# A change to a kernel

A Trainium2 kernel in raw Bass. Each change is traced through the code before it is run; then its result is given, and at the end why.

## The inputs

From the reference program:

~~~python
kernel_name = 'mk_gnn_preln_d1_gnn_r8_6d69e6'
~~~

The reference program's inputs, by name, type and shape:

~~~text
x: float32 [6250, 64]
src: int32 [200000]
dst: int32 [200000]
edge_attr_8: float32 [200000, 8]
L0_gnn_pp_W1: float32 [64, 64]
L0_gnn_pp_b1: float32 [64]
L0_gnn_pp_W2: float32 [64, 64]
L0_gnn_pp_b2: float32 [64]
L0_gnn_pi_W1: float32 [128, 64]
L0_gnn_pi_b1: float32 [64]
L0_gnn_pi_W2: float32 [64, 64]
L0_gnn_pi_b2: float32 [64]
L0_gnn_pi_W3: float32 [64, 512]
L0_gnn_ii_W1: float32 [64, 64]
L0_gnn_ii_b1: float32 [64]
L0_gnn_ii_W2: float32 [64, 64]
L0_gnn_ii_b2: float32 [64]
~~~

## The kernel

This version passes the check below. Parts that the changes do not touch are left out, as marked.

~~~python
from contextlib import ExitStack
import numpy as np
import concourse.bass as bass
from concourse import mybir
def program(nc, x, src, dst, edge_attr, pp_W1, pp_b1, pp_W2, pp_b2, pi_W1, pi_b1, pi_W2, pi_b2, pi_W3,
            ii_W1, ii_b1, ii_W2, ii_b2, out, u_tab, v_tab, loc_tab):
    f32, i32, u32, bf16 = mybir.dt.float32, mybir.dt.int32, mybir.dt.uint32, mybir.dt.bfloat16
    ALU, ACT, AX = mybir.AluOpType, mybir.ActivationFunctionType, mybir.AxisListType
    N, D = x.shape
    E, NB = edge_attr.shape
    P = 128
    EPS = 1e-5
    NPP = 50
    NP = N // NPP
    PAIRS = NPP // 2
    CHUNKS = [(q, min(4, PAIRS - q)) for q in range(0, PAIRS, 4)]
    NC = len(CHUNKS)
    HALF = 24
    X_CUTS = [0, 8, 24, 50]
    ON_ACT = (5, 6)
    SHARES = (slice(0, 112), slice(112, NP))
    TILES = 4
    GE = P * TILES
    FULL = E // GE
    PART = (E - FULL * GE) // TILES
    NG = FULL + 1
    RB = 4
    RQ = -(-NG // RB)
    W = P // 3
    BW = 512
    NBLK = -(-N // BW)
    F = NB * D
    FC = F // P
    NBT = TILES * NB
    QT = P // TILES
    UR = 8
    VR = 4
    HR = 4
    BR = 8
    BT = 4
    PIECE = 16
    PIECES = -(-FULL // PIECE)
    LD = 8
    UN = UR
    EARLY = N // 5 * 4
    EPP, LPP = EARLY // NP, (N - EARLY) // NP
    SLICE = 7
    BATCHES = -(-EPP // SLICE)
    LATE_G = NG - 33
    Y_STEP = LATE_G + 6
    LOOP_END = Y_STEP // UN * UN
    TURN = NG - 4
    assert EPP * NP == EARLY and LPP * NP == N - EARLY and LPP == 10 and Y_STEP + 4 * BATCHES < NG + 4
    assert NP * NPP == N and PART * TILES + FULL * GE == E and F == FC * P and NG <= PIECE * PIECES
    assert 3 * NB <= QT == 32 and UN % BR == 0 and 2 * D == P and RQ <= P
    ctx = ExitStack()
    with ctx:
        def sb(name, shape, dt=f32):
            return ctx.enter_context(nc.sbuf_tensor(name, shape, dt))
        def sem(name):
            return ctx.enter_context(nc.semaphore(name))
        def sems(name, n):
            return [sem(f"{name}{i}") for i in range(n)]
        x_sb = sb("x_sb", [NP, NPP * D])
        basis = sb("basis", [P, NG * NBT])
        src_e = sb("src_e", [P, NG * TILES], i32)
        loc_e = sb("loc_e", [P, NG * TILES])
        dst_e = loc_e[:, :].bitcast(i32)
        base_row = sb("base_row", [1, NG], i32)
        acc_all = sb("acc_all", [P, NBLK * BW])
        acc = acc_all[0:D + 1, :]
        ident = sb("ident", [P, P])
        ident_b = sb("ident_b", [P, P], bf16)
        iota_f = sb("iota_f", [P, BW])
        iota_i = sb("iota_i", [P, 2], i32)
        iota_p = sb("iota_p", [P, 3])
        iota_8 = sb("iota_8", [P, 1])
        spread = sb("spread", [P, NB, D], bf16)
        g_sb = sb("g_sb", [P, FC, D])
        w_out = sb("w_out", [D + 1, D])
        z_bias = sb("z_bias", [P, 1])
        s_bias = sb("s_bias", [P, 1])
        fast = sb("fast", [1, 1], i32)
        u_rows = sb("u_rows", [P, UR, TILES, D])
        v_win = sb("v_win", [3 * W, VR, D], bf16)
        loc_bc = sb("loc_bc", [P, VR, GE], bf16)
        hot_t = sb("hot_t", [3 * W, 2, GE], bf16)
        hot = sb("hot", [P, HR, TILES, W])
        st_sb = sb("st_sb", [P, 2, GE])
        b_parts = sb("b_parts", [P, 2 * PIECE, TILES, QT], bf16)
        b_rest = sb("b_rest", [P, PIECE, TILES, NB])
        bt_sb = sb("bt_sb", [P, BR, P], bf16)
        o_sb = sb("o_sb", [P, 2, FC, GE])
        tt_sb = sb("tt_sb", [P, 2, 2 * P])
        t_sb = sb("t_sb", [P, 2, TILES, D + 1])
# ... lines 96 to 103 left out
        b1col = sb("b1col", [P, 1])
        p2 = sb("p2", [D, D])
        iw1 = sb("iw1", [D, D])
        wraw = sb("wraw", [D, 3, D])
        w3 = sb("w3", [D, D * NB])
        wt = sb("wt", [D, 3, D])
        a12 = sb("a12", [D, 2, D])
        w3t = sb("w3t", [D, F])
        b2col = sb("b2col", [D, 1])
        pb1col = sb("pb1col", [D, 1])
        b2row = sb("b2row", [1, D])
        uvw = sb("uvw", [P, 2, P])
        stats = sb("stats", [NP, 7, NPP])
        rowst = sb("rowst", [RQ, 5, RB])
        span1 = sb("span1", [1, 2])
        ones1 = sb("ones1", [1, P])
        zero1 = sb("zero1", [P, 1])
        dst_raw = sb("dst_raw", [RQ, RB, GE], i32)
        loc_rows = sb("loc_rows", [RQ, RB, TILES, P], bf16)
        a_t = acc_all[:, 0:PAIRS * NP]
        def v_part(c):
            start = PAIRS * NP + 12 * D * c if c < 4 else 12 * D * (c - 4)
            return acc_all[0:NP, start:start + 3 * D * CHUNKS[c][1]].bitcast(bf16).rearrange(
                "p (i w d) -> p i w d", w=3, d=D)
        h_t = st_sb[:, :, 0:4 * NP]
        u_out = basis[0:NP, 8 * PIECE * NBT:8 * PIECE * NBT + NPP * D].rearrange("p (i d) -> p i d", d=D)
        v_rest = loc_bc[0:NP].rearrange("p r e -> p (r e)").bitcast(f32).rearrange("p (r i d) -> p r i d", r=2, d=D)
        node_area = o_sb[0:NP, :, :, :].rearrange("p a c e -> p (a c e)")
        xn = node_area[:, 0:NPP * D].rearrange("p (i d) -> p i d", d=D)
        bn = node_area[:, NPP * D:NPP * (D + 6)].rearrange("p (i s) -> p i s", s=6)
        spread_ps = ctx.enter_context(nc.psum_tensor("spread_ps", [P, TILES, FC * P], f32))
        bank = [spread_ps[:, i, :] for i in range(TILES)] + [
            ctx.enter_context(nc.psum_tensor(f"bank{i}", [P, 512], f32))[:, :] for i in range(TILES, 8)]
        s_ps = [bank[4][:, 0:2 * P], bank[5][:, 0:2 * P]]
        z_ps, t_ps = bank[6][:, 0:2 * P], bank[6][:, 2 * P:2 * P + TILES * D]
        seg_ps = bank[7][0:D + 1, 0:W]
        y_area = bank[7][0:NP, D:D + SLICE * D]
        blk_ps = bank[7][0:D + 1, :]
        x_in = sems("x_in", len(X_CUTS) - 1)
        w1_in = sem("w1_in")
        w2_in = sem("w2_in")
        weights_in = sem("weights_in")
        padded = sem("padded")
        consts = sem("consts")
        rows_in = sem("rows_in")
        first = sem("first")
        var_made = sem("var_made")
        sq_done = sem("sq_done")
        scales = sem("scales")
        normed_v = sem("normed_v")
        normed_a = sem("normed_a")
        wprep_pe = sem("wprep_pe")
        wprep_act = sem("wprep_act")
        made = sem("made")
        ht_ps_ready = sem("ht_ps_ready")
        ht_ready = sem("ht_ready")
        a_ps_ready = sem("a_ps_ready")
        a_ready = sem("a_ready")
        u_ps_ready = sem("u_ps_ready")
        u_ready = sem("u_ready")
        u_stored = sem("u_stored")
        v_ps_ready = sem("v_ps_ready")
        v_first = sem("v_first")
        v_rested = sem("v_rested")
        v_second = sem("v_second")
        v_ready = sem("v_ready")
        v_stored = sem("v_stored")
        rows_done = sem("rows_done")
        loc_made = sem("loc_made")
        loc_stored = sem("loc_stored")
        starts_ps = sem("starts_ps")
        flag_ready = sem("flag_ready")
        base_read = sem("base_read")
        loc_ps = sem("loc_ps")
        acc_zero = sem("acc_zero")
        held = sem("held")
        ld = sems("ld", LD)
        last_in = sem("last_in")
        cols_in = sem("cols_in")
        u_in = sems("u_in", UR)
        v_in = sems("v_in", VR)
        loc_in = sems("loc_in", VR)
        part1 = sem("part1_")
        part1r = sem("part1r")
        part2 = sem("part2_")
        part3 = sem("part3_")
        loc_ready = sem("loc_ready")
        hot_t_ready = sem("hot_t_ready")
        hot_ready = sem("hot_ready")
        s_ready = sem("s_ready")
        st_ready = sem("st_ready")
        turned = sem("turned")
        spread_ready = sem("spread_ready")
        o_ready = sem("o_ready")
        z_ready = sem("z_ready")
        tt_ready = sem("tt_ready")
        t_ps_ready = sem("t_ps_ready")
        t_ready = sem("t_ready")
        seg_ready = sem("seg_ready")
        acc_done = sem("acc_done")
        g_idx = sem("g_idx")
        g_rows = sem("g_rows")
        g_s = sem("g_s")
        g_ps = sem("g_ps")
        g_turned = sem("g_turned")
        g_st = sem("g_st")
        g_spread = sem("g_spread")
        g_o = sem("g_o")
        g_z = sem("g_z")
        g_tt = sem("g_tt")
        g_tps = sem("g_tps")
        g_t = sem("g_t")
        g_hot = sem("g_hot")
        g_seg = sem("g_seg")
        acc_ready = sem("acc_ready")
        y_ps = sem("y_ps")
        y_ready = sem("y_ready")
        x_again = sem("x_again")
        stored = sem("stored")
        block = ctx.enter_context(nc.Block())
        def nodes_of(c):
            q0, n = CHUNKS[c]
            return slice(2 * q0, 2 * (q0 + n)), 2 * n
        def ld_count(k):
            return 32 * (k // LD + 1)
        N_WEIGHTS = 8
        STEPS = range(NG + 5)
        def slices_of(b):
            return range(SLICE * b, min(SLICE * b + SLICE, EPP))
        def has(g):
            return 0 <= g < NG
        def store_late(eng, b, some):
            cols = slice(b * LPP // 2 * D, (b + 1) * LPP // 2 * D)
            ol = out[EARLY:N, :].rearrange("(p i) d -> p (i d)", i=LPP)
            eng.dma_start(ol[some, cols], x_sb[some, EPP * D:][:, cols]).then_inc(stored, 16)
        @block.sync
        def _(sp):
            xv = x.rearrange("(p i) d -> p (i d)", i=NPP)
            for k, (lo, hi) in enumerate(zip(X_CUTS, X_CUTS[1:])):
                for some in SHARES:
                    sp.dma_start(x_sb[some, lo * D:hi * D], xv[some, lo * D:hi * D]).then_inc(x_in[k], 16)
            edges = edge_attr[0:FULL * GE, :].rearrange("(g p j) b -> p g (j b)", p=P, j=TILES)
            bv = basis[:, :].rearrange("p (g f) -> p g f", f=NBT)
            ids = lambda of: of[0:FULL * GE].rearrange("(g p j) -> p g j", p=P, j=TILES)
            src_to = src_e[:, :].rearrange("p (g j) -> p g j", j=TILES)
            dst_to = dst_e.rearrange("p (g j) -> p g j", j=TILES)
            rest = lambda of: of[FULL * GE:E].rearrange("(p j) -> p j", j=TILES)
            def cut_of(k):
                return slice(k * PIECE, min((k + 1) * PIECE, FULL))
            def load_src(k):
                sp.dma_start(src_to[:, cut_of(k), :], ids(src)[:, cut_of(k), :]).then_inc(ld[k % LD], 16)
            def load_basis(k):
                sp.dma_start(bv[:, cut_of(k), :], edges[:, cut_of(k), :]).then_inc(ld[k % LD], 16)
            def load_last():
                sp.dma_start(src_e[0:PART, FULL * TILES:], rest(src)).then_inc(last_in, 16)
                sp.dma_start(basis[0:PART, FULL * NBT:], edge_attr[FULL * GE:E, :].rearrange(
                    "(p j) b -> p (j b)", j=TILES)).then_inc(last_in, 16)
            col = lambda v: v.rearrange("(p a) -> p a", a=1)
            row = lambda v: v.rearrange("(a d) -> a d", a=1)
            twice = lambda v: v.rearrange("(a p c) -> a p c", a=1, c=1).to_broadcast([2, D, 1])
            for dest, source in [
                (b2col[:], col(pp_b2)), (pb1col[:], col(pi_b1)), (b2row[:], row(pi_b2)), (w3[:], pi_W3),
# ... lines 266 to 269 left out
            whole = (RB - 1) * RQ
            sp.dma_start(dst_raw[:, 0:RB - 1, :], dst[0:whole * GE].rearrange(
                "(b q e) -> q b e", b=RB - 1, e=GE)).then_inc(rows_in, 16)
            sp.dma_start(dst_raw[0:FULL - whole, RB - 1, :], dst[whole * GE:FULL * GE].rearrange(
                "(q e) -> q e", e=GE)).then_inc(rows_in, 16)
            sp.dma_start(dst_raw[FULL - whole:FULL - whole + 1, RB - 1, 0:E - FULL * GE],
                         dst[FULL * GE:E].rearrange("(q e) -> q e", q=1)).then_inc(rows_in, 16)
            load_basis(0)
            load_src(0)
# ... lines 279 to 304 left out
            def load_x():
                sides = [(0, EPP, x[0:EARLY, :]), (EPP, NPP, x[EARLY:N, :])]
                for lo, hi, of in sides:
                    for some in SHARES:
                        sp.dma_start(x_sb[some, lo * D:hi * D], of.rearrange("(p i) d -> p (i d)", i=hi - lo)[some, :]
                                     ).then_inc(x_again, 16)
            oe = out[0:EARLY, :].rearrange("(p i) d -> p (i d)", i=EPP)
            def store_early(lo, hi):
                cols = slice(lo * D, hi * D)
                for some in SHARES:
                    sp.dma_start(oe[some, cols], x_sb[some, cols]).then_inc(stored, 16)
            def store_rest():
                sp.wait_ge(y_ready, BATCHES)
                store_early(4 * SLICE, EPP)
                for b in range(2):
                    sp.wait_ge(y_ready, BATCHES + b + 1)
                    store_late(sp, b, SHARES[0])
                sp.wait_ge(stored, 128)
            with sp.If(is_fast):
                store_v()
                for n in range(NG):
                    if has(n):
                        g = n
                        k = g // PIECE + 2
                        if g % PIECE == 0 and k < PIECES:
                            if k >= LD:
                                sp.wait_ge(part1, k - LD + 1)
# ... lines 332 to 337 left out
                        if g == NG - 6:
                            sp.wait_ge(y_ready, 4)
                            store_early(0, 4 * SLICE)
                        start = sp.value_load(base_row[0:1, g:g + 1], min_val=0, max_val=N - W)
                        if g >= VR:
                            sp.wait_ge(hot_t_ready, g - VR + 1)
                        sp.dma_start(loc_bc[0:3 * W, g % VR, :], loc_tab[g:g + 1, :].to_broadcast(
                            [3 * W, GE])).then_inc(loc_in[g % VR], 16)
                        if g >= VR:
                            sp.wait_ge(s_ready, g - VR + 1)
                        sp.dma_start(v_win[:, g % VR, :], v_tab[bass.ds(start, W), :, :].rearrange("n w d -> w n d")
                                     ).then_inc(v_in[g % VR], 16)
                store_rest()
            with sp.Else():
# ... lines 352 to 366 left out
        def _(pool):
            nc.gpsimd.memset(w1[:], 0.0)
            nc.gpsimd.memset(dst_raw[:, RB - 1, :], N)
            pool.drain().then_inc(padded, 1)
            nc.gpsimd.memset(ident[:], 0.0)
            pool.drain()
# ... lines 373 to 377 left out
            nc.gpsimd.iota(iota_i[:, 0:1], pattern=[[0, 1]], base=0, channel_multiplier=1)
            pool.drain().then_inc(consts, 1)
            nc.gpsimd.iota(iota_f[:], pattern=[[1, BW]], base=0, channel_multiplier=0,
                           allow_small_or_imprecise_dtypes=True)
# ... lines 382 to 385 left out
            nc.gpsimd.memset(dst_e[:, FULL * TILES:], N)
            pool.drain().then_inc(consts, 1)
            pool.wait_ge(flag_ready, 1)
            is_fast = pool.value_load(fast[0:1, 0:1], min_val=0, max_val=1)
# ... lines 390 to 422 left out
        def _(act):
# ... lines 424 to 433 left out
            def root(h):
                i = (slice(0, HALF), slice(HALF, NPP))[h]
                act.wait_ge(var_made, h + 1)
                nc.scalar.activation(stats[:, 4, i], stats[:, 3, i], ACT.Sqrt).then_inc(sq_done, 1)
            def norm(c, h):
                act.wait_ge(scales, h + 1)
                i, n = nodes_of(c)
                for k in range(i.start, i.stop):
                    last = nc.scalar.activation(xn[:, k, :], x3[:, k, :], ACT.Identity, bias=stats[:, 6, k:k + 1],
                                                scale=stats[:, 5, k:k + 1])
                last.then_inc(normed_a, 1)
            def relu(c):
                n = CHUNKS[c][1] * NP
                act.wait_ge(ht_ps_ready, c + 1)
                if c >= 2:
                    act.wait_ge(a_ps_ready, c - 1)
                nc.scalar.activation(h_t[:, c % 2, 0:n], bank[c % 2][:, 0:n], ACT.Relu).then_inc(ht_ready, 1)
            def tanh(c):
                q0, n = CHUNKS[c]
                act.wait_ge(a_ps_ready, c + 1)
                nc.scalar.activation(a_t[:, q0 * NP:(q0 + n) * NP], bank[2 + c % 2][:, 0:n * NP], ACT.Tanh,
                                     bias=b1col[:, 0:1]).then_inc(a_ready, 1)
# ... lines 456 to 480 left out
            def v_one(c):
                n = 2 * CHUNKS[c][1]
                act.wait_ge(v_ps_ready, c + 1)
                nc.scalar.copy(v_part(c)[:, :, 0, :],
                               bank[c % 4][0:NP, 0:n * D].rearrange("p (i d) -> p i d", d=D)).then_inc(v_first, 1)
            def v_two(c):
                n = 2 * CHUNKS[c][1]
                act.wait_ge(v_rested, c + 1)
                nc.scalar.copy(v_part(c)[:, :, 1, :], v_rest[:, c % 2, 0:n, :]).then_inc(v_second, 1)
            def places(b):
                return nc.scalar.activation(loc_rows[:, b, :, :].rearrange("q a (j e) -> q a j e", j=TILES),
                                            dst_raw[:, b, :].rearrange("q (a e j) -> q a j e", a=TILES, j=TILES),
                                            ACT.Identity, bias=rowst[:, 4, b:b + 1])
            act.wait_ge(rows_done, 1)
            for c in range(NC + 1):
# ... lines 496 to 501 left out
                if c == RB - 1:
                    act.drain().then_inc(loc_made, 1)
                if c == 1:
                    act.wait_ge(wprep_pe, 4)
# ... lines 506 to 511 left out
            act.wait_ge(v_stored, 32 * NC)
            nc.scalar.copy(acc, zero1[0:D + 1, 0:1].to_broadcast([D + 1, NBLK * BW])).then_inc(acc_zero, 1)
            act.wait_ge(flag_ready, 1)
            is_fast = act.value_load(fast[0:1, 0:1], min_val=0, max_val=1)
            def tanh_z(r):
                return nc.scalar.activation(tt_sb[:, r, :], z_ps, ACT.Tanh, bias=z_bias[:, 0:1])
            def copy_t(r):
                return nc.scalar.copy(t_sb[:, r, :, 0:D].rearrange("p (h q) c -> p q h c", h=2),
                                      t_ps.rearrange("p (q h c) -> p q h c", q=2, h=2))
            def copy_st(r):
                tiles = st_sb[:, r, :].rearrange("p (a q j e) -> p j q a e", a=TILES, q=2, j=2)
                for j in range(2):
                    part = slice(j * D, (j + 1) * D)
                    for h in range(2):
                        last = nc.scalar.activation(tiles[h * D:(h + 1) * D, j], s_ps[r][part].rearrange(
                            "p (q a e) -> p q a e", q=2, a=TILES), ACT.Identity, bias=s_bias[part, 0:1])
                return last
            def make_s(n):
                act.wait_ge(s_ready, n + 1)
                if has(n - 2):
                    act.wait_ge(o_ready, n - 1)
                copy_st(n % 2).then_inc(st_ready, 1)
            def make_t(g):
                act.wait_ge(z_ready, g + 1)
                if g >= 2:
                    act.wait_ge(t_ps_ready, g - 1)
                tanh_z(g % 2).then_inc(tt_ready, 1)
                act.wait_ge(t_ps_ready, g + 1)
                if g >= 2:
                    act.wait_ge(seg_ready, g - 1)
                copy_t(g % 2).then_inc(t_ready, 1)
            def store_rest():
                for b in range(2):
                    act.wait_ge(y_ready, BATCHES + b + 1)
                    store_late(act, b, SHARES[1])
# ... lines 547 to 555 left out
            with act.Else():
                with act.Fori(0, NG) as g:
                    act.wait_ge(g_ps, g + 1)
                    copy_st(0)
                    act.drain().then_inc(g_st, 1)
                    act.wait_ge(g_z, g + 1)
                    tanh_z(0).then_inc(g_tt, 1)
# ... lines 563 to 566 left out
        def _(dve):
            x3 = x_sb[:, :].rearrange("p (i d) -> p i d", d=D)
            def bn_stats(i):
                for k in i:
                    last = nc.vector.bn_stats(bn[:, k, :], x3[:, k, :])
                return last
            def variance(h):
# ... lines 574 to 583 left out
                nc.vector.tensor_tensor(stats[:, 3, i], stats[:, 2, i], stats[:, 1, i], ALU.add).then_inc(var_made, 1)
                nc.vector.tensor_scalar(stats[:, 0, i], stats[:, 0, i], 0.5, None, ALU.mult)
            def scale(h):
                i = (slice(0, HALF), slice(HALF, NPP))[h]
                dve.wait_ge(sq_done, h + 1)
                nc.vector.reciprocal(stats[:, 5, i], stats[:, 4, i])
                dve.drain()
                nc.vector.scalar_tensor_tensor(out=stats[:, 6, i], in0=stats[:, 0, i], scalar=-1.0,
                                               in1=stats[:, 5, i], op0=ALU.mult, op1=ALU.mult).then_inc(scales, 1)
            def norm(c):
                i, n = nodes_of(c)
                wide = [NP, n, D]
                nc.vector.tensor_tensor(xn[:, i, :], x3[:, i, :], stats[:, 0, i].unsqueeze(2).to_broadcast(wide),
                                        ALU.subtract)
                dve.drain()
                nc.vector.tensor_tensor(xn[:, i, :], xn[:, i, :], stats[:, 5, i].unsqueeze(2).to_broadcast(wide),
                                        ALU.mult).then_inc(normed_v, 1)
            def u_copy(c):
                i, n = nodes_of(c)
                dve.wait_ge(u_ps_ready, c + 1)
                nc.vector.tensor_copy(u_out[:, i, :], bank[4 + c % 2][0:NP, 0:n * D].rearrange(
                    "p (i d) -> p i d", d=D)).then_inc(u_ready, 1)
            dve.wait_ge(x_in[0], 32)
# ... lines 607 to 622 left out
            nc.vector.tensor_copy(ident_b[:], ident[:])
            nc.vector.tensor_copy(iota_p[:, 0:1], iota_i[:, 0:1])
            nc.vector.tensor_scalar(iota_i[:, 1:2], iota_i[:, 0:1], NB - 1, None, ALU.bitwise_and)
            dve.drain()
            for k in (1, 2):
                nc.vector.tensor_scalar(iota_p[:, k:k + 1], iota_p[:, 0:1], float(k * W), float(W), ALU.is_ge,
                                        ALU.mult)
            nc.vector.tensor_copy(iota_8[:], iota_i[:, 1:2])
            dve.drain()
            nc.vector.tensor_tensor(iota_p[:, 1:2], iota_p[:, 1:2], iota_p[:, 2:3], ALU.add)
            u_copy(0)
            dve.wait_ge(rows_in, 48)
            nc.vector.tensor_reduce(out=rowst[:, 0, :], in_=dst_raw[:], axis=AX.X, op=ALU.min)
            dve.drain()
            nc.vector.tensor_scalar(rowst[:, 2, :], rowst[:, 0, :], float(N - W), None, ALU.min)
            u_copy(1)
            dve.drain()
            nc.vector.tensor_reduce(out=rowst[:, 1, :], in_=dst_raw[:], axis=AX.X, op=ALU.max)
            nc.vector.tensor_scalar(rowst[:, 4, :], rowst[:, 2, :], -1.0, None, ALU.mult)
            u_copy(2)
            dve.drain()
            nc.vector.tensor_reduce(
                out=rowst[FULL - (RB - 1) * RQ:FULL - (RB - 1) * RQ + 1, 1, RB - 1:RB],
                in_=dst_raw[FULL - (RB - 1) * RQ:FULL - (RB - 1) * RQ + 1, RB - 1, 0:E - FULL * GE],
                axis=AX.X, op=ALU.max)
            dve.drain()
            nc.vector.tensor_tensor(rowst[:, 3, :], rowst[:, 1, :], rowst[:, 2, :], ALU.subtract
                                    ).then_inc(rows_done, 1)
            nc.vector.tensor_tensor(iota_p[:, 0:1], iota_p[:, 0:1], iota_p[:, 1:2], ALU.subtract)
            u_copy(3)
            dve.wait_ge(consts, 2)
            nc.vector.tensor_scalar(spread[:], iota_f[:, 0:NB].unsqueeze(2).to_broadcast([P, NB, D]),
                                    iota_8[:, 0:1], None, ALU.is_equal).then_inc(made, 1)
            u_copy(4)
            u_copy(5)
# ... lines 658 to 660 left out
            nc.vector.tensor_reduce(out=span1[:, 1:2], in_=bank[2][0:1, LATE_G:NG], axis=AX.X, op=ALU.min)
            dve.drain()
            nc.vector.tensor_scalar(span1[:, 1:2], span1[:, 1:2], float(EARLY), float(W), ALU.is_lt, ALU.mult)
            dve.drain()
            nc.vector.tensor_tensor(span1[:, 0:1], span1[:, 0:1], span1[:, 1:2], ALU.max)
            dve.drain()
            nc.vector.tensor_scalar(fast[:], span1[:, 0:1], float(W), None, ALU.is_lt).then_inc(flag_ready, 1)
            nc.vector.tensor_copy(base_row[:], bank[2][0:1, 0:NG]).then_inc(base_read, 1)
            dve.wait_ge(flag_ready, 1)
            is_fast = dve.value_load(fast[0:1, 0:1], min_val=0, max_val=1)
            def v_less(c):
                n = 2 * CHUNKS[c][1]
                dve.wait_ge(v_first, c + 1)
                if c >= 2:
                    dve.wait_ge(v_ready, c - 1)
                nc.vector.tensor_tensor(v_rest[:, c % 2, 0:n, :], bank[c % 4][0:NP, 0:n * D].rearrange(
                    "p (i d) -> p i d", d=D), v_part(c)[:, :, 0, :], ALU.subtract).then_inc(v_rested, 1)
            def v_three(c):
                n = 2 * CHUNKS[c][1]
                dve.wait_ge(v_second, c + 1)
                nc.vector.tensor_tensor(v_part(c)[:, :, 2, :], v_rest[:, c % 2, 0:n, :], v_part(c)[:, :, 1, :],
                                        ALU.subtract).then_inc(v_ready, 1)
# ... lines 683 to 687 left out
            def products(r):
                return nc.vector.tensor_tensor(
                    o_sb[:, r, :, :].rearrange("p c (j e) -> p j c e", j=TILES),
                    st_sb[:, r, :].rearrange("p (j e) -> p j e", j=TILES).unsqueeze(2).to_broadcast(
                        [P, TILES, FC, P]),
                    spread_ps[:, :, :].rearrange("p j (c e) -> p j c e", c=FC), ALU.mult)
            def span_of(k):
                return min(PIECE, NG - k * PIECE)
            def parts_of(k):
                return b_parts[:, k % 2 * PIECE:k % 2 * PIECE + span_of(k), :, :]
            def rest_of(k):
                return b_rest[:, 0:span_of(k), :, :]
            def basis_of(k):
                return basis[:, k * PIECE * NBT:(k * PIECE + span_of(k)) * NBT].rearrange(
                    "p (g t b) -> p g t b", t=TILES, b=NB)
            def split_first(k):
                dve.wait_ge(ld[k % LD], ld_count(k))
                if k == PIECES - 1:
                    dve.wait_ge(last_in, 32)
                if k >= 2:
                    dve.wait_ge(turned, (k - 1) * (PIECE // BT))
                nc.vector.tensor_copy(parts_of(k)[:, :, :, 0:NB], basis_of(k)).then_inc(part1, 1)
            def split_less(k):
                dve.wait_ge(part1, k + 1)
                nc.vector.tensor_tensor(rest_of(k), basis_of(k), parts_of(k)[:, :, :, 0:NB], ALU.subtract
                                        ).then_inc(part1r, 1)
            def split_second(k):
                dve.wait_ge(part1r, k + 1)
                nc.vector.tensor_copy(parts_of(k)[:, :, :, NB:2 * NB], rest_of(k)).then_inc(part2, 1)
            def split_third(k):
                dve.wait_ge(part2, k + 1)
                nc.vector.tensor_tensor(parts_of(k)[:, :, :, 2 * NB:3 * NB], rest_of(k),
                                        parts_of(k)[:, :, :, NB:2 * NB], ALU.subtract).then_inc(part3, 1)
            def turn(m):
                g = m * BT
                dve.wait_ge(part3, g // PIECE + 1)
                if g >= BR:
                    dve.wait_ge(spread_ready, g - BR + BT)
                nc.vector.transpose(
                    bt_sb[:, g % BR:g % BR + BT, :].rearrange("p g e -> p (g e)"),
                    b_parts[:, g % (2 * PIECE):g % (2 * PIECE) + BT, :, :].rearrange("p g t q -> p (g t q)")
                ).then_inc(turned, 1)
            def places():
                dve.wait_ge(loc_ps, 1)
                for a in range(TILES):
                    last = nc.vector.tensor_copy(loc_e[:, :].rearrange("p (g a) -> p a g", a=TILES)[:, a],
                                                 bank[4 + a][:, 0:NG])
                last.then_inc(loc_ready, 1)
            def pick_t(g):
                dve.wait_ge(loc_in[g % VR], 16 * (g // VR + 1))
                if g >= 2:
                    dve.wait_ge(s_ready, g - 1)
                nc.vector.tensor_scalar(hot_t[:, g % 2, :], loc_bc[0:3 * W, g % VR, :], iota_p[0:3 * W, 0:1], None,
                                        ALU.is_equal).then_inc(hot_t_ready, 1)
            def add_early(b):
                cols = slice(slices_of(b).start * D, slices_of(b).stop * D)
                dve.wait_ge(y_ps, b + 1)
                nc.vector.tensor_tensor(x_sb[:, cols], x_sb[:, cols], y_area[:, 0:len(slices_of(b)) * D], ALU.add
                                        ).then_inc(y_ready, 1)
            def add_late():
                for b in range(2):
                    cols = slice((EPP + b * LPP // 2) * D, (EPP + (b + 1) * LPP // 2) * D)
                    dve.wait_ge(y_ps, BATCHES + b + 1)
                    nc.vector.tensor_tensor(x_sb[:, cols], x_sb[:, cols], bank[b][0:NP, 0:LPP // 2 * D], ALU.add
                                            ).then_inc(y_ready, 1)
            with dve.If(is_fast):
                split_first(0)
                split_less(0)
                split_second(0)
                split_third(0)
                turn(0)
                places()
                pick_t(0)
                for n in STEPS:
                    if n == 4:
                        dve.wait_ge(acc_zero, 1)
                    if has(n - 4):
                        g = n - 4
                        start = dve.value_load(base_row[0:1, g:g + 1], min_val=EARLY if g >= LATE_G else 0,
                                               max_val=N - W)
                        window = acc_all[0:D + 1, bass.ds(start, W)]
                        if g >= 1:
                            dve.wait_ge(acc_done, g)
                        dve.wait_ge(seg_ready, g + 1)
                        nc.vector.tensor_tensor(window, window, seg_ps, ALU.add).then_inc(acc_done, 1)
                    b = (n - Y_STEP) // 4 - 1
                    if n >= Y_STEP + 4 and n % 4 == Y_STEP % 4 and b < BATCHES:
                        dve.wait_ge(x_again, 64)
                        add_early(b)
                    k = n // PIECE + 1
                    if k < PIECES:
                        if n % PIECE == 6:
                            split_first(k)
                        if n % PIECE == 8:
                            split_less(k)
                        if n % PIECE == 10:
                            split_second(k)
                        if n % PIECE == 12:
                            split_third(k)
                    if n % BT == 2 and has(n + 2):
                        turn((n + 2) // BT)
                    if has(n + 1):
                        pick_t(n + 1)
                    if has(n - 2):
                        g = n - 2
                        if g == 0:
                            dve.wait_ge(loc_ready, 1)
                        if g >= HR:
                            dve.wait_ge(seg_ready, g - HR + 1)
                        nc.vector.tensor_tensor(
                            hot[:, g % HR, :, :],
                            loc_e[:, g * TILES:(g + 1) * TILES].unsqueeze(2).to_broadcast([P, TILES, W]),
                            iota_f[:, 0:W].unsqueeze(1).to_broadcast([P, TILES, W]),
                            ALU.is_equal).then_inc(hot_ready, 1)
                    if has(n - 1):
                        g = n - 1
                        dve.wait_ge(st_ready, g + 1)
                        if g >= 2:
                            dve.wait_ge(z_ready, g - 1)
                        dve.wait_ge(spread_ready, g + 1)
                        products(g % 2).then_inc(o_ready, 1)
                add_late()
            with dve.Else():
                for k in range(PIECES - LD, PIECES):
                    dve.wait_ge(ld[k % LD], ld_count(k))
                dve.wait_ge(last_in, 32)
                dve.wait_ge(cols_in, 16 * (PIECES + 1))
                dve.wait_ge(acc_zero, 1)
                dve.sem_inc(g_seg, 1)
                with dve.Fori(0, NG) as g:
                    nc.vector.tensor_copy(idx_u[:], src_e[:, bass.ds(g * TILES, TILES)])
                    nc.vector.tensor_copy(dcur[:], dst_e[:, bass.ds(g * TILES, TILES)])
                    for a in range(TILES):
                        for j in range(TILES):
                            nc.vector.tensor_copy(dhot[QT * j:QT * (j + 1), a:a + 1],
                                                  dst_e[QT * a:QT * (a + 1), bass.ds(g * TILES + j, 1)])
                    values = basis[:, bass.ds(g * NBT, NBT)].rearrange("p (t b) -> p t b", b=NB)
                    parts = b_parts[:, 0, :, :]
                    left = b_rest[:, 0, :, :]
                    nc.vector.tensor_copy(parts[:, :, 0:NB], values)
                    dve.drain()
                    nc.vector.tensor_scalar(idx_v[:], dcur[:], float(N - 1), None, ALU.min).then_inc(g_idx, 1)
                    nc.vector.tensor_tensor(left, values, parts[:, :, 0:NB], ALU.subtract)
                    dve.drain()
                    nc.vector.tensor_copy(parts[:, :, NB:2 * NB], left)
                    dve.drain()
                    nc.vector.tensor_tensor(parts[:, :, 2 * NB:3 * NB], left, parts[:, :, NB:2 * NB], ALU.subtract)
                    dve.drain()
                    nc.vector.transpose(bt_sb[:, 0, :], parts.rearrange("p t q -> p (t q)")).then_inc(g_turned, 1)
                    dve.wait_ge(g_rows, (g + 1) * (2 * TILES * 16))
                    nc.vector.tensor_tensor(s_sb[:], u_rows[:, 0], v_rows[:, :, 0, :], ALU.add)
                    for w in (2, 1):
                        dve.drain()
                        last = nc.vector.tensor_tensor(s_sb[:], s_sb[:], v_rows[:, :, w, :], ALU.add)
                    last.then_inc(g_s, 1)
# ... lines 843 to 846 left out
                    with dve.Fori(0, NBLK) as blk:
                        dve.wait_ge(g_seg, g * NBLK + blk + 1)
                        for j in range(TILES):
                            last = nc.vector.tensor_scalar(hot_blk[:, j, :], iota_f[:], dhot[:, j:j + 1], None,
                                                           ALU.is_equal)
                        last.then_inc(g_hot, 1)
                        dve.drain()
                        nc.vector.tensor_scalar(dhot[:], dhot[:], -float(BW), None, ALU.add)
                        dve.wait_ge(g_seg, g * NBLK + blk + 2)
                        block_sums = acc_all[0:D + 1, bass.ds(blk * BW, BW)]
                        nc.vector.tensor_tensor(block_sums, block_sums, blk_ps, ALU.add)
                        dve.drain()
                dve.drain().then_inc(acc_ready, 1)
                dve.wait_ge(x_again, 64)
                for b in range(BATCHES):
# ... lines 862 to 864 left out
        def _(pe):
            TWICE = (slice(0, D), slice(D, P))
            def transposes(c):
# ... lines 868 to 874 left out
                for q in range(n):
                    last = nc.tensor.transpose(
                        bank[c % 2][:, q * NP:(q + 1) * NP],
                        xn[:, 2 * (q0 + q):2 * (q0 + q) + 2, :].rearrange("p i d -> p (i d)"), ident[0:NP, 0:NP])
                last.then_inc(ht_ps_ready, 1)
            def layer1(c):
                n = CHUNKS[c][1] * NP
                pe.wait_ge(ht_ready, c + 1)
                if c >= 2:
                    pe.wait_ge(a_ready, c - 1)
                if c == 0:
                    pe.wait_ge(w1_in, 48)
                nc.tensor.matmul(bank[2 + c % 2][:, 0:n], w1[:], h_t[:, c % 2, 0:n], start=True,
                                 stop=True).then_inc(a_ps_ready, 1)
            def layer2(c, side, to):
                q0, n = CHUNKS[c]
                for q in range(n):
                    last = nc.tensor.matmul(
                        to[0:NP, q * 2 * D:(q + 1) * 2 * D].rearrange("p (i d) -> p i d", d=D),
                        a_t[:, (q0 + q) * NP:(q0 + q + 1) * NP], uvw[:, :, side * D:(side + 1) * D],
                        start=True, stop=True)
                return last
            def u_rows_of(c):
                pe.wait_ge(a_ready, c + 1)
                if c == 0:
                    pe.wait_ge(wprep_act, 3)
                if c >= 2:
                    pe.wait_ge(u_ready, c - 1)
                layer2(c, 0, bank[4 + c % 2]).then_inc(u_ps_ready, 1)
            def v_rows_of(c):
                if c >= 4:
                    pe.wait_ge(v_rested, c - 3)
                layer2(c, 1, bank[c % 4]).then_inc(v_ps_ready, 1)
            def warm(n):
                for _ in range(n):
                    nc.tensor.matmul(bank[7][:, 0:P], ident[:], ident[:], start=True, stop=True)
# ... lines 911 to 984 left out
            is_fast = pe.value_load(fast[0:1, 0:1], min_val=0, max_val=1)
            def has_group(n, u, lag, first, last_pass):
                if first:
                    return u >= lag
                return not last_pass or n + u - lag < NG
            def sum_v(u):
                for q in range(2):
                    for j in range(2):
                        tile = 2 * q + j
                        nc.tensor.matmul(
                            s_ps[u % 2][TWICE[j], q * P:(q + 1) * P].rearrange("k (a e) -> k a e", a=TILES),
                            v_win[:, u % VR, :],
                            hot_t[:, u % 2, :].rearrange("w (a t e) -> w t a e", a=TILES, t=TILES)[:, tile],
                            start=(q == 0), stop=False)
            def place_rows(rows, r, alone):
                for q in range(2):
                    last = nc.tensor.matmul(s_ps[r][:, q * P:(q + 1) * P],
                                            rows[:, 2 * q:2 * q + 2, :].rearrange("p j k -> p (j k)"), ident[:],
                                            start=alone and q == 0, stop=(q == 1))
                return last
            def spread_basis(r):
                for c in range(FC):
                    for a in range(TILES):
                        q = slice(QT * a, QT * a + 3 * NB)
                        last = nc.tensor.matmul(spread_ps[:, a, c * P:(c + 1) * P],
                                                spread[q, 2 * c:2 * c + 2, :].rearrange("p b k -> p (b k)"),
                                                bt_sb[q, r, :], start=True, stop=True)
                return last
            def z_group(r):
                for c in range(FC):
                    for h in range(2):
                        last = nc.tensor.matmul(z_ps[h * D:(h + 1) * D, 0:2 * P], g_sb[:, c, :],
                                                o_sb[:, r, c, 2 * h * P:(2 * h + 2) * P],
                                                start=(c == 0), stop=(c == FC - 1))
                return last
            def t_transposes(r):
                for q in range(2):
                    last = nc.tensor.transpose(t_ps[:, q * P:(q + 1) * P], tt_sb[:, r, q * P:(q + 1) * P], ident[:])
                return last
            early = acc[:, 0:EARLY].rearrange("c (p i) -> c i p", i=EPP)
            late = acc[:, EARLY:N].rearrange("c (p i) -> c i p", i=LPP)
            def y_slice(to, sums):
                for part in (slice(0, D), slice(D, NP)):
                    last = nc.tensor.matmul(to[part, :], sums[:, part], w_out[:], start=True, stop=True)
                return last
            def y_early(b, r):
                i = slices_of(b)
                for k in i[2 * r:2 * r + 2]:
                    last = y_slice(y_area[:, (k - i.start) * D:(k - i.start + 1) * D], early[:, k, :])
                    if k == i.stop - 1:
                        last.then_inc(y_ps, 1)
            def y_late():
                for b in range(2):
                    for i in range(LPP // 2):
                        last = y_slice(bank[b][0:NP, i * D:(i + 1) * D], late[:, b * LPP // 2 + i, :])
                    last.then_inc(y_ps, 1)
            def step(n, u, first, last_pass):
                def of(lag):
                    return has_group(n, u, lag, first, last_pass)
                def seen(lag, more=0):
                    return n + (u - lag + 1 + more)
                def newest():
                    pe.wait_ge(v_in[u % VR], n * (16 // VR) + 16 * (u // VR + 1))
                    pe.wait_ge(hot_t_ready, seen(0))
                    if of(2):
                        pe.wait_ge(st_ready, seen(2))
                    sum_v(u)
                    pe.wait_ge(u_in[u], n * (64 // UR) + 64)
                    place_rows(u_rows[:, u, :, :], u % 2, False).then_inc(s_ready, 1)
                turned_step = last_pass and n + u >= TURN
                if of(0) and not turned_step:
                    newest()
                if of(1):
                    if (u - 1) % BT == 0:
                        pe.wait_ge(turned, (n >> 2) + ((u - 1) // BT + 1))
                    if of(2):
                        pe.wait_ge(o_ready, seen(2))
                    spread_basis((u - 1) % BR).then_inc(spread_ready, 1)
                if of(2):
                    pe.wait_ge(o_ready, seen(2))
                    if of(3):
                        pe.wait_ge(t_ready, seen(3))
                    z_group(u % 2).then_inc(z_ready, 1)
                if of(3):
                    pe.wait_ge(t_ready, seen(3))
                    pe.wait_ge(hot_ready, seen(3))
                    if of(4):
                        pe.wait_ge(acc_done, seen(4))
                    if last_pass:
                        b, r = divmod(n + u - Y_STEP, 4)
                        if r == 0 and 1 <= b <= BATCHES:
                            pe.wait_ge(y_ready, b)
                        if 0 <= b < BATCHES:
                            y_early(b, r)
                    for j in range(TILES):
                        last = nc.tensor.matmul(seg_ps, t_sb[:, (u - 3) % 2, j, :], hot[:, (u - 3) % HR, j, :],
                                                start=(j == 0), stop=(j == TILES - 1))
                    last.then_inc(seg_ready, 1)
                if of(2):
                    pe.wait_ge(tt_ready, seen(2))
                    t_transposes(u % 2).then_inc(t_ps_ready, 1)
                if of(0) and turned_step:
                    newest()
            with pe.If(is_fast):
                pe.wait_ge(loc_ready, 1)
                for u in range(UN):
                    step(0, u, True, False)
                with pe.Fori(UN, LOOP_END, UN) as n:
                    for u in range(UN):
                        step(n, u, False, False)
                for n in range(LOOP_END, NG + 5, UN):
                    for u in range(UN):
                        step(n, u, False, True)
                pe.wait_ge(acc_done, NG)
                y_late()
            with pe.Else():
                with pe.Fori(0, NG) as g:
                    pe.wait_ge(g_s, g + 1)
                    place_rows(s_sb, 0, True).then_inc(g_ps, 1)
                    pe.wait_ge(g_turned, g + 1)
                    spread_basis(0).then_inc(g_spread, 1)
                    pe.wait_ge(g_o, g + 1)
# ... lines 1107 to 1124 left out
NAMES = ["x", "src", "dst", "edge_attr_8"] + ["L0_gnn_" + n for n in (
    "pp_W1", "pp_b1", "pp_W2", "pp_b2", "pi_W1", "pi_b1", "pi_W2", "pi_b2", "pi_W3", "ii_W1", "ii_b1", "ii_W2",
    "ii_b2")]
def kernel(**inputs):
# ... lines 1129 to 1132 left out
    aps = [nc.dram_tensor(n, arrays[n].shape, mybir.dt.from_np(arrays[n].dtype), kind="ExternalInput").ap()
# ... lines 1134 to 1136 left out
    out = nc.dram_tensor("out", (n_nodes, d), f32, kind="ExternalOutput").ap()
    u_tab = nc.dram_tensor("u_tab", (n_nodes, d), f32).ap()
    v_tab = nc.dram_tensor("v_tab", (n_nodes, 3, d), mybir.dt.bfloat16).ap()
    loc_tab = nc.dram_tensor("loc_tab", (392, 512), mybir.dt.bfloat16).ap()
# ... lines 1141 to 1144 left out
~~~

## The check

Each version is built for the chip and then run in the instruction-level simulator with its race detector on. The run must end, and the outputs must be finite and agree with the reference within bounds. A version can fail by a data race, a semaphore race, a deadlock, NaN or inf, wrong values, a read of memory that it has not written, or a refusal by the build. The simulator fills memory that was never written with NaN and refuses most reads of bytes that still belong to an earlier tile.

## Change 1, to the kernel above

~~~diff
--- before.py
+++ after.py
@@ -44,7 +44,7 @@
     UN = UR
     EARLY = N // 5 * 4
     EPP, LPP = EARLY // NP, (N - EARLY) // NP
-    SLICE = 7
+    SLICE = 6
     BATCHES = -(-EPP // SLICE)
     LATE_G = NG - 33
     Y_STEP = LATE_G + 6
@@ -137,7 +137,9 @@
         s_ps = [bank[4][:, 0:2 * P], bank[5][:, 0:2 * P]]
         z_ps, t_ps = bank[6][:, 0:2 * P], bank[6][:, 2 * P:2 * P + TILES * D]
         seg_ps = bank[7][0:D + 1, 0:W]
-        y_area = bank[7][0:NP, D:D + SLICE * D]
+        y_area = bank[7][0:NP, 2 * D:2 * D + SLICE * D]
+        iota_ps = bank[7][:, D:D + W]
+        pick_ps = bank[7][0:3 * W, D + W:D + W + 1]
         blk_ps = bank[7][0:D + 1, :]
         x_in = sems("x_in", len(X_CUTS) - 1)
         w1_in = sem("w1_in")
@@ -188,6 +190,7 @@
         part2 = sem("part2_")
         part3 = sem("part3_")
         loc_ready = sem("loc_ready")
+        iota_ready = sem("iota_ready")
         hot_t_ready = sem("hot_t_ready")
         hot_ready = sem("hot_ready")
         s_ready = sem("s_ready")
@@ -733,12 +736,17 @@
                     last = nc.vector.tensor_copy(loc_e[:, :].rearrange("p (g a) -> p a g", a=TILES)[:, a],
                                                  bank[4 + a][:, 0:NG])
                 last.then_inc(loc_ready, 1)
+            def iotas():
+                dve.wait_ge(loc_ready, 1)
+                nc.vector.tensor_copy(pick_ps, iota_p[0:3 * W, 0:1])
+                nc.vector.tensor_copy(iota_ps, iota_f[:, 0:W])
+                dve.drain().then_inc(iota_ready, 1)
             def pick_t(g):
                 dve.wait_ge(loc_in[g % VR], 16 * (g // VR + 1))
                 if g >= 2:
                     dve.wait_ge(s_ready, g - 1)
-                nc.vector.tensor_scalar(hot_t[:, g % 2, :], loc_bc[0:3 * W, g % VR, :], iota_p[0:3 * W, 0:1], None,
-                                        ALU.is_equal).then_inc(hot_t_ready, 1)
+                nc.vector.tensor_tensor(hot_t[:, g % 2, :], loc_bc[0:3 * W, g % VR, :],
+                                        pick_ps.to_broadcast([3 * W, GE]), ALU.is_equal).then_inc(hot_t_ready, 1)
             def add_early(b):
                 cols = slice(slices_of(b).start * D, slices_of(b).stop * D)
                 dve.wait_ge(y_ps, b + 1)
@@ -757,6 +765,8 @@
                 split_third(0)
                 turn(0)
                 places()
+                iotas()
+                dve.wait_ge(iota_ready, 1)
                 pick_t(0)
                 for n in STEPS:
                     if n == 4:
@@ -769,6 +779,18 @@
                         if g >= 1:
                             dve.wait_ge(acc_done, g)
                         dve.wait_ge(seg_ready, g + 1)
+                    if has(n + 1):
+                        pick_t(n + 1)
+                    if has(n - 2):
+                        r = n - 2
+                        if r >= HR:
+                            dve.wait_ge(seg_ready, r - HR + 1)
+                        nc.vector.tensor_tensor(
+                            hot[:, r % HR, :, :],
+                            loc_e[:, r * TILES:(r + 1) * TILES].unsqueeze(2).to_broadcast([P, TILES, W]),
+                            iota_ps.unsqueeze(1).to_broadcast([P, TILES, W]),
+                            ALU.is_equal).then_inc(hot_ready, 1)
+                    if has(n - 4):
                         nc.vector.tensor_tensor(window, window, seg_ps, ALU.add).then_inc(acc_done, 1)
                     b = (n - Y_STEP) // 4 - 1
                     if n >= Y_STEP + 4 and n % 4 == Y_STEP % 4 and b < BATCHES:
@@ -786,19 +808,6 @@
                             split_third(k)
                     if n % BT == 2 and has(n + 2):
                         turn((n + 2) // BT)
-                    if has(n + 1):
-                        pick_t(n + 1)
-                    if has(n - 2):
-                        g = n - 2
-                        if g == 0:
-                            dve.wait_ge(loc_ready, 1)
-                        if g >= HR:
-                            dve.wait_ge(seg_ready, g - HR + 1)
-                        nc.vector.tensor_tensor(
-                            hot[:, g % HR, :, :],
-                            loc_e[:, g * TILES:(g + 1) * TILES].unsqueeze(2).to_broadcast([P, TILES, W]),
-                            iota_f[:, 0:W].unsqueeze(1).to_broadcast([P, TILES, W]),
-                            ALU.is_equal).then_inc(hot_ready, 1)
                     if has(n - 1):
                         g = n - 1
                         dve.wait_ge(st_ready, g + 1)
@@ -1067,6 +1076,8 @@
                     z_group(u % 2).then_inc(z_ready, 1)
                 if of(3):
                     pe.wait_ge(t_ready, seen(3))
+                    if first and u == 3:
+                        pe.wait_ge(hot_ready, seen(3, 1))
                     pe.wait_ge(hot_ready, seen(3))
                     if of(4):
                         pe.wait_ge(acc_done, seen(4))
~~~

### Trace

1. Hunks in order.
- `SLICE` 7 to 6, which alters `BATCHES`, `slices_of`, the assert, `store_early` bounds and `y_early`.
- `y_area` moves to columns 2*D on. New `iota_ps` and `pick_ps` are also in bank 7.
- New semaphore `iota_ready`.
- New `iotas()` writes bank 7. `pick_t` becomes a `tensor_tensor` reading `pick_ps`.
- `iotas()` and a wait follow `places()`.
- In the DVE loop, `pick_t(n + 1)` and the `hot` build move between `dve.wait_ge(seg_ready, g + 1)` and the window add. The `hot` build reads `iota_ps`, and the old block with its `loc_ready` wait is removed.
- PE at `first and u == 3` gains `pe.wait_ge(hot_ready, seen(3, 1))`.

2. Layout of bank 7, in fp32 columns with D = 64, W = 42. `seg_ps` is 0..41, `iota_ps` 64..105, `pick_ps` 106. `y_area` is 128..128+384 = 512, exactly the bank end of 512. There is no overlap and no overrun. `blk_ps` covers the whole bank, but only in the Else branch, which never calls `iotas()` in the printed lines.

3. Batches. EPP = 50 - 10 = 40, so `BATCHES` = 7. `loc_tab` has 392 rows; NG near 391 gives LATE_G 358, Y_STEP 364. The assert reads 364 + 28 = 392 < 395 and holds for any NG, since Y_STEP + 28 = NG + 1. `y_early(b, r)` takes two slices per r: b = 0 gives 0,1 / 2,3 / 4,5 / none, with `y_ps` incremented at k = 5. b = 6 covers 36..39, incremented at r = 1, k = 39. Each batch increments once. `store_early(0, 24)` after `y_ready` 4 covers batches 0..3 = slices 0..23; the rest is stored after `y_ready` 7. `stored` gains 64 from the early stores and 64 from the late ones, so the wait for 128 matches.

4. Operand rules. `pick_t` has `loc_bc` (SBUF, bf16) and `pick_ps` (PSUM, fp32): one PSUM input. The `hot` build has `loc_e` in SBUF and `iota_ps` in PSUM, again one. The PSUM page states that a VectorE instruction given two PSUM tensor inputs reads the second as zeros; that does not arise, and the window add still has just `seg_ps`. Both copies write 4-byte elements. The broadcast of `[126, 1]` to `[126, 512]` has the form already used for `zero1`. Comparisons are of small integers, so the values equal the old ones.

5. Who writes the new bytes before the first read? `iota_f` is covered by `dve.wait_ge(consts, 2)`. `iota_p[:, 0:1]` is finished by the subtract, with later drains. `iotas()` writes both PSUM areas, drains into `iota_ready`, and DVE waits for 1 before `pick_t(0)`. Both reads are closed.

6. Could `iotas()` destroy bank 7 content still wanted, or collide with PE? `places()` reads `bank[4 + a][:, 0:NG]`, so a = 3 is bank 7; its copy carries the `loc_ready` increment and `iotas()` waits for that. PE runs `pe.wait_ge(loc_ready, 1)` before step 0. `warm` writes bank 7 columns 0..127, over the new areas. Its call sites are in left-out lines, but they precede the fast branch. Bank 7 must hold the loc values from `loc_ps` until `loc_ready`, so a warm in that interval would spoil the passing version too, and the fast branch as printed calls none.

7. Does a matmul with start erase the constants? Seg matmuls use `start=(j == 0)` in bank 7. The Trainium skill, "PSUM — Partial Sum Buffer", states that the clear touches the written bits of the whole bank and leaves data outside the output intact. VectorE reads the data, and no later matmul writes columns 64..106. The `y_area` slices already sit through such clears before `add_early` reads them.

8. The sharp question: does a DVE read of bank 7 run beside a PE write there? The same page makes disjoint columns of one bank and quadrant a collision, so order is needed.
- DVE steps 0 to 3: reads are pick_t(0) to pick_t(4), hot(0), hot(1). PE first writes bank 7 at step 3. There `seen(3, 1)` = 0 + (3 - 3 + 1 + 1) = 2, so it waits for `hot_ready` 2, raised by hot(1) in DVE step 3. pick_t(4) precedes hot(1) on the strictly FIFO VectorE queue. Without the added line only `hot_ready` 1 would be required.
- DVE step 4: waits `seg_ready` 1, then pick_t(5), hot(2), then the add raises `acc_done` 1. PE step 4 waits `acc_done` = 4 - 4 + 1 = 1 before its seg matmuls.
- Step 200: DVE waits `seg_ready` 197, reads, then raises `acc_done` 197. PE step 200 waits 197.
- Step 390: pick_t(390) is already done and pick_t(391) is absent; hot(388) lies between `seg_ready` 387 and `acc_done` 387. The last hot(390) at step 392 has a group 388 to bracket it.
Every such read is bracketed.

9. Y writes in the same bank. `y_early` stands after the `acc_done` wait and before the seg matmuls, hence inside the same bracket. `add_early` runs after the window add has already released `acc_done`. At step 368 it is batch 0; PE step 368 has b = 1, r = 0 and waits `y_ready` 1 before any bank 7 write. At 392 it is batch 6 and PE waits `y_ready` 7, allowed by `1 <= b <= BATCHES`. Group 389 exists there, so the wait is reached.

10. Can delaying `acc_done` behind `pick_t` close a cycle? At DVE step n, pick_t(n+1) needs `s_ready` n, from PE step n-1. That step needs `acc_done` n-4, raised at DVE step n-1. In turned steps (n-1 >= 387) `newest()` comes after the seg matmuls and transposes, yet still only needs `acc_done` n-4, `tt_ready` for group n-3 and `hot_t_ready` n, picked at DVE step n-2. Its `y_ready` wait is for a batch added by DVE step n-1 at the latest. So there is no loop.
`loc_in` for n+1 hangs on `hot_t_ready` n-2. SP stops at g = 385 for `y_ready` 4, raised at DVE step 380, whose pick is 381, loaded earlier.
At the start, hot(1) in DVE step 3 needs `s_ready` 3 and the products of step 2 done, all from PE step 2 or earlier, or from the start of step 3 itself.

11. Moved block hazards. `hot_t` reuse still waits `s_ready` g-1; `hot` slot reuse still waits `seg_ready` r-HR+1. The dropped `loc_ready` wait is repeated in `iotas()`. `window` and `start` are computed before the moved block and are not rebound there. The window read-after-write keeps `acc_done` g and `acc_zero` at n = 4. `turn` and `split_*` now follow the picks: turn at n serves PE step n+3, and no pick needs it.

12. Semaphore `iota_ready` has one increment and one wait. The printed list stays far below 256. The bodies of ACT's fast loop, part of Pool and the Else tail are left out; nothing printed ties them to the new areas.

13. Weighing. No fault was followed to an end. The riskiest access is the read of `iota_ps` and `pick_ps` beside the seg matmuls in bank 7; it is closed by `pe.wait_ge(hot_ready, seen(3, 1))` at first, and afterwards by the reads sitting between the `seg_ready` wait and the `acc_done` increment. The forecast is a pass, with leftover doubt on how broadcast PSUM operands are treated.

Verdict before the run: it passes the check (chance of passing: 86 in 100).

### Result

The version passed the check. It also gave the right result on a Trainium2 chip.

## Why change 1 passed

A near version failed with a data race:

~~~text
PsumBankConflict: PSUM bank conflict (core 0): DVE READ(bank5) and the earlier PE WRITE(bank5) both use PSUM bank 5, partitions 0-31, and nothing orders them: the earlier instruction is PE instruction #162 and engine DVE is only synchronized with PE instructions through #156.
Prior Instruction I-27958 :  PE Matmult out=[dt.float32@bank5_set+128:[[512, 128], [1, 128]]] in=[dt.float32@ident_set:[[128, 128], [1, 128]], dt.float32@u_rows_set+384:[[2048, 128], [1, 128]]] start_tensor_calc=False stop_tensor_calc=True tile_size=(128, 128) tile_position=(0, 0)  update:S[s_ready]++1
[cut]
~~~

From that version to this one (the hunks that bear on the fault; 2 others are left out):

~~~diff
--- before.py
+++ after.py
@@ -45,5 +45,5 @@
     EARLY = N // 5 * 4
     EPP, LPP = EARLY // NP, (N - EARLY) // NP
-    SLICE = 7
+    SLICE = 6
     BATCHES = -(-EPP // SLICE)
     LATE_G = NG - 33
@@ -138,8 +138,8 @@
         z_ps, t_ps = bank[6][:, 0:2 * P], bank[6][:, 2 * P:2 * P + TILES * D]
         seg_ps = bank[7][0:D + 1, 0:W]
-        y_area = bank[7][0:NP, D:D + SLICE * D]
+        y_area = bank[7][0:NP, 2 * D:2 * D + SLICE * D]
+        iota_ps = bank[7][:, D:D + W]
+        pick_ps = bank[7][0:3 * W, D + W:D + W + 1]
         blk_ps = bank[7][0:D + 1, :]
-        iota_ps = bank[5][:, 2 * P:2 * P + W]
-        pick_ps = bank[5][0:3 * W, 2 * P + 64:2 * P + 65]
         x_in = sems("x_in", len(X_CUTS) - 1)
         w1_in = sem("w1_in")
@@ -780,4 +780,16 @@
                             dve.wait_ge(acc_done, g)
                         dve.wait_ge(seg_ready, g + 1)
+                    if has(n + 1):
+                        pick_t(n + 1)
+                    if has(n - 2):
+                        r = n - 2
+                        if r >= HR:
+                            dve.wait_ge(seg_ready, r - HR + 1)
+                        nc.vector.tensor_tensor(
+                            hot[:, r % HR, :, :],
+                            loc_e[:, r * TILES:(r + 1) * TILES].unsqueeze(2).to_broadcast([P, TILES, W]),
+                            iota_ps.unsqueeze(1).to_broadcast([P, TILES, W]),
+                            ALU.is_equal).then_inc(hot_ready, 1)
+                    if has(n - 4):
                         nc.vector.tensor_tensor(window, window, seg_ps, ALU.add).then_inc(acc_done, 1)
                     b = (n - Y_STEP) // 4 - 1
@@ -797,17 +809,4 @@
                     if n % BT == 2 and has(n + 2):
                         turn((n + 2) // BT)
-                    if has(n + 1):
-                        pick_t(n + 1)
-                    if has(n - 2):
-                        g = n - 2
-                        if g == 0:
-                            dve.wait_ge(iota_ready, 2)
-                        if g >= HR:
-                            dve.wait_ge(seg_ready, g - HR + 1)
-                        nc.vector.tensor_tensor(
-                            hot[:, g % HR, :, :],
-                            loc_e[:, g * TILES:(g + 1) * TILES].unsqueeze(2).to_broadcast([P, TILES, W]),
-                            iota_ps.unsqueeze(1).to_broadcast([P, TILES, W]),
-                            ALU.is_equal).then_inc(hot_ready, 1)
                     if has(n - 1):
                         g = n - 1
@@ -1078,4 +1077,6 @@
                 if of(3):
                     pe.wait_ge(t_ready, seen(3))
+                    if first and u == 3:
+                        pe.wait_ge(hot_ready, seen(3, 1))
                     pe.wait_ge(hot_ready, seen(3))
                     if of(4):
~~~

The easiest place to break is a VectorE read of `iota_ps` or `pick_ps` beside a TensorE write to the same bank. The PSUM skill page gives the rule, and the checker's message agrees: two engines on one bank and quadrant collide even at disjoint columns, so every pair needs an order.

The near version kept the constants in `bank[5]`, which is also `s_ps[1]`. The message names PE instruction #162, a matmul from `u_rows` into bank5 that updates `s_ready`. This is `place_rows` on an odd step. VectorE was synchronized only through #156. The printed part of the message does not name the reader, but the counts fit the `pick_ps` read of pick_t(2). It waits only for `s_ready` 1, and step 1's `newest()` issues six more matmuls, #157 to #162. The first `iota_ps` read, hot(0), follows pick_t(3), which already waits for `s_ready` 2, the increment of #162.

This version puts the constants in `bank[7]`, which the fast loop writes only in the seg and y matmuls. From step 4 the reads sit after `dve.wait_ge(seg_ready, g + 1)` and before the add that raises `acc_done`, and PE waits for `acc_done` before writing. At step 200 both counts are 197. Steps 0 to 3 have no such add. There `pe.wait_ge(hot_ready, seen(3, 1))` waits for 2, that is hot(1), which follows pick_t(4) in the VectorE queue. `SLICE = 6` makes `y_area` end at column 512.

The trace in hindsight. The forecast was right. Step 8 decided it, and its counts recount: `hot_ready` 2 at the start, `acc_done` 1 at step 4, 197 at step 200. Step 9 closes the y writes in the same bank.

Step 10 is false in "still only needs `acc_done` n-4, `tt_ready` for group n-3 and `hot_t_ready` n". PE step n-1 also waits for `hot_ready` n-3, `o_ready` n-2, `t_ready`, `v_in` and `u_in`, among others. The first two come from DVE step n-2, so the conclusion stands.

Step 3's "NG near 391" is a guess from the 392 rows of `loc_tab`, and steps 8 to 10 rest their last trips on it. Step 6 on `warm` and step 12 rested partly on left-out lines. The result settles the doubt about broadcast PSUM operands, in the simulator and on the chip.

To carry over. When constants move into a PSUM bank that TensorE also writes, bracket every VectorE read by bank, not by column: after the semaphore of the last write and before the increment that frees the next. Check the first trips, where that increment does not exist yet.
